# A change to a kernel

A Trainium2 kernel in raw Bass. Each change is traced through the code before it is run; then its result is given, and at the end why.

## The inputs

From the reference program:

~~~python
kernel_name = 'mk_gnn_ffn_d1_gnn_r8_d37eb0'
~~~

The reference program's inputs, by name, type and shape:

~~~text
x: float32 [6250, 256]
src: int32 [100000]
dst: int32 [100000]
L0_gnn_W1: float32 [512, 256]
L0_gnn_g1: float32 [512]
L0_gnn_b1: float32 [512]
L0_gnn_W2: float32 [256, 512]
L0_gnn_g2: float32 [256]
L0_gnn_b2: float32 [256]
L0_ffn_W1: float32 [256, 1024]
L0_ffn_b1: float32 [1024]
L0_ffn_Wg: float32 [1024, 8]
L0_ffn_bg: float32 [8]
L0_ffn_Wd: float32 [8, 1024, 256]
L0_ffn_bd: float32 [8, 256]
~~~

## The kernel

This version passes the check below. Parts that the changes do not touch are left out, as marked.

~~~python
from contextlib import ExitStack
import concourse.bass as bass
from concourse import mybir
F32, F16, I32, F32R = mybir.dt.float32, mybir.dt.float16, mybir.dt.int32, mybir.dt.float32r
I16, U8 = mybir.dt.int16, mybir.dt.uint8
ACT = mybir.ActivationFunctionType
ALU = mybir.AluOpType
AX = mybir.AxisListType
P = 128
N, C, IC, HID, NEXP, NE = 6250, 256, 512, 1024, 8, 100000
EPS = 1e-5
NT = -(-N // P)
NP_ = NT * P
LAST = N - (NT - 1) * P
KC, KI, KH = C // P, IC // P, HID // P
# ... lines 16 to 19 left out
PACK = 3
BASEONE, SHIFT = float(1 << 15), 8
ROUND = float(3 << 22)
ROLES = 3
SPAN = ((0, 2 * NT), (NT, 4 * NT), (3 * NT, 5 * NT))
# ... lines 25 to 30 left out
DENSE = (29, 30)
LAG = (3, 1)
NADJ = max(DENSE)
NG = NT - DENSE[0]
NBUILT = NT - NADJ
# ... lines 36 to 42 left out
PARTS = (6, 6, 5)
PT = len(PARTS)
BT = max(PARTS)
GR = 6
GOR = 4
# ... lines 48 to 50 left out
ROW = 8
PHASES = P // ROW
EW = 800
EPAD = EW * P
PHASE_ROWS = EPAD // P + 1
# ... lines 56 to 59 left out
T1SCALE = 2048.0
# ... lines 61 to 68 left out
def gnn_ffn_kernel(nc, x, src, dst, w1t, g1, b1, w2t, g2, b2, fw1, fb1, fwg, fbg, fwd, fbd, out, upto=99):
    with ExitStack() as ctx:
# ... lines 71 to 85 left out
        def at(name, off, shape, dt):
            return nc.alloc_sbuf_tensor_at(name, shape, dt, offset=base + off)
        R1, R2, R3, R4, R5 = 0, 52224, 102400, 152576, 177664
        END = 229368 - base
        m.at = at
        m.r1, m.r2, m.r3, m.r4, m.r5 = R1, R2, R3, R4, R5
        m.x = at("x_sb", R2, [P, NT, C], F32)
        m.table1 = at("table1", R1, [P, NT, 2 * C], F16)
# ... lines 94 to 100 stand in the diff
        m.oh_x = at("oh_x", R3 + 54016, [P, XT, P], F16)
        m.wd_at, m.rows_at = R1, R1 + 4 * NEXP * KH * C
        m.ff_at = m.rows_at + 50976
# ... lines 104 to 106 left out
        m.w1 = at("fw1_parts", m.ff_at, [P, W1ITEMS, 2, 512], F16)
        m.end = END
        take = Place(m, R5)
# ... lines 110 to 112 left out
        m.tile_tab = m.at("tile_tab", take.next, [P, 2, 64], I32)
        m.gsrc = small("gsrc", [NG, TPG], I32)
        m.gloc = small("gloc", [NG, TPG], F32)
        m.id32 = small("id32", [P], F32)
# ... lines 117 to 121 left out
        m.disP, m.rstd = m.roots[:, 0, :], m.roots[:, 1, :]
# ... lines 123 to 146 left out
        assert spare.next <= R5
# ... lines 148 to 150 left out
        m.stats2 = m.at("stats2", R5 + take.next - R5 - KI * NSB * 24, [P, KC, NT, 6], F32)
        m.work = take.next
        m.ps = ctx.enter_context(nc.psum_tensor("ps", [P, 8, 512], F32))
        m.src_pad = nc.dram_tensor("src_pad", [EPAD], I32, kind="Internal").ap()
        m.dst_pad = nc.dram_tensor("dst_pad", [EPAD], I32, kind="Internal").ap()
        m.edge_rows = nc.dram_tensor("edge_rows", [NROWS, P], I32, kind="Internal").ap()
        m.xn_dram = nc.dram_tensor("xn_dram", [NP_, 2 * C], F16, kind="Internal").ap()
# ... lines 158 to 164 stand in the diff
        args = Names()
        args.x, args.src, args.dst, args.out = x, src, dst, out
        args.w1t, args.g1, args.b1, args.w2t, args.g2, args.b2 = w1t, g1, b1, w2t, g2, b2
        args.fw1, args.fb1, args.fwg, args.fbg, args.fwd, args.fbd = fw1, fb1, fwg, fbg, fwd, fbd
        m.agg = aggregate_tensors(m)
        m.w1_raw, m.s_w1raw = at("w1_raw", R3, [P, KC, IC], F32), m.middle_sem("d_raw")
# ... lines 171 to 187 left out
        self.m, self.next = m, start
# ... lines 189 to 196 left out
def back_slot(i):
    return -i % 3
# ... lines 199 to 201 left out
    for _ in range(3):
        link(dve.tensor_tensor(t, y, y, ALU.mult))
        link(dve.scalar_tensor_tensor(t, t, -0.5, v, ALU.mult, ALU.mult))
        last = dve.scalar_tensor_tensor(y, t, 1.5, y, ALU.add, ALU.mult)
# ... lines 206 to 210 left out
def prepare(nc, m, a):
    SEG, SIGNS = 200, 8
    NS = EW // SEG
# ... lines 214 to 220 left out
    at = lambda name, off, shape, dt: m.at(name, off, shape, dt)
# ... lines 222 to 231 left out
    take = Place(m, m.r3 + 37632)
# ... lines 233 to 237 left out
    take = Place(m, m.r1 + 31232)
# ... lines 239 to 243 left out
    take = Place(m, m.work)
# ... lines 245 to 250 left out
    sel, firstm = take("sel", [P, WJ], F32), take("firstm", [P, NADJ + 1, 2], F32)
# ... lines 252 to 259 left out
    nth, lidx, gcol = take("nth", [P, NR], F32), take("lidx", [P, NR], I32), take("gcol", [P, NR], F32)
    squares, tmp = take("squares", [P, 2, NT], F32), take("rs_tmp", [P, 2, NT], F32)
# ... lines 262 to 268 stand in the diff
    s_edges, s_lrow = m.sem("a_edges"), m.sem("a_lrow")
    s_xa, s_xb, s_xtail, s_shift, s_xn, s_par = (S("a_" + n) for n in ("xa", "xb", "xtail", "shift", "xn", "par"))
    s_first, s_firstm, s_deg, s_wa, s_bs, s_rowi = (S("a_" + n) for n in ("first", "firstm", "deg", "wa", "bs", "rowi"))
    s_bc, s_col, s_idx, s_lidx, s_lsp, s_lT, s_gl = (S("a_" + n) for n in ("bc", "col", "idx", "lidx", "lsp", "lT", "gl"))
    s_over, s_overs, s_gcol, s_levels = S("a_over"), S("a_overs"), S("a_gcol"), S("a_levels")
    s_scale, s_hi, s_lo, s_out, s_gsrc = S("a_scale"), S("a_hi"), S("a_lo"), S("a_out"), S("a_gsrc")
# ... lines 275 to 289 left out
    def sync(sp):
        rows = lambda of, p0, p1: of[p0 * EW:p1 * EW].rearrange("(p n) -> p n", n=EW)
        before = lambda p0, p1: bass.AP(a.dst.tensor, p0 * EW - SEG, [[EW, p1 - p0], [1, SEG]])
# ... lines 293 to 310 left out
        to = bass.AP(m.edge_rows.tensor, P, [[EW, P], [PHASE_ROWS * P - ROW, PHASES], [1, EW]])
        sp.dma_start(to, words[:, :].unsqueeze(1).to_broadcast([P, PHASES, EW])).then_inc(s_rows, 16)
        scales[0](sp)
        sp.dma_start(m.dst_pad.rearrange("(p n) -> p n", n=EW), dst_e[:, SEG:]).then_inc(s_kept, 16)
        sp.dma_start(m.src_pad.rearrange("(p n) -> p n", n=EW), src_i[:, :]).then_inc(s_kept, 16)
        scales[6](nc, sp)
# ... lines 317 to 322 stand in the diff
        sp.wait_ge(s_par, 64)
        sp.wait_ge(s_kept, 32)
    def scalar(act):
        act.wait_ge(s_nodeh, 1)
        n = 0
        for t0, t1 in SEARCH:
            for t in range(t0, t1):
# ... lines 330 to 332 left out
                act.activation(signs[:, n % SIGNS, :], m.ps[:, NEAR[n % 4], 0:SEG], ACT.Sign, bias=nodeh[:, t:t + 1], scale=-1.0,
# ... lines 334 to 336 left out
        act.activation(m.bstart[:, :], m.ps[:, 6, 0:NT + 1], ACT.Copy).then_inc(s_bs, 1)
        def normalise(g):
            t0, t1 = STORES[g]
            for i in range(t0 + BY_DVE, t1):
                last = act.activation(m.x[:, i, :], m.x[:, i, :], ACT.Identity, bias=shift[:, i:i + 1], scale=gain[:, i:i + 1])
            last.then_inc(s_xn, 1)
        act.wait_ge(s_shift, 1)
        normalise(0)
        act.wait_ge(s_kept, 32)
        act.wait_ge(s_rows, 16)
# ... lines 347 to 352 stand in the diff
                act.activation(planes[b // 2][:, j0:j1, :], m.ps[:, KBANK[b], 0:(j1 - j0) * WP].rearrange("e (k p) -> e k p", p=WP), ACT.Copy).then_inc(s_keys, 1)
            if g == WEIGHTS:
# ... lines 355 to 359 left out
            act.wait_ge(s_xd, g + 1)
            act.wait_ge(s_xn, g + 1)
            act.activation(m.table1[:, t0:t1, :C], m.x[:, t0:t1, :], ACT.Copy).then_inc(s_hi, 1)
# ... lines 363 to 365 left out
        act.activation(m.gloc[:, :, :].rearrange("p g j -> p (g j)"), m.ps[:, 5, 0:NL], ACT.Copy).then_inc(s_gl, 1)
    def gpsimd(pool):
# ... lines 368 to 389 left out
        pool.iota(w5[:, :], [[WIN, WJ]], base=NBUILT * P + WIN // 2, channel_multiplier=HALF, allow_small_or_imprecise_dtypes=True).then_inc(s_const, 1)
# ... lines 391 to 411 left out
        for j in range(WJ):
            pool.indirect_dma_start(edges[:, j, :], None, m.edge_rows,
                                    bass.IndirectOffsetOnAxis(ap=wrow[:, j:j + 1], axis=0)).then_inc(s_edges, 16)
# ... lines 415 to 418 left out
        for c in range(NR):
            pool.indirect_dma_start(lrow[:, c, :], None, m.edge_rows,
                                    bass.IndirectOffsetOnAxis(ap=lidx[:, c:c + 1], axis=0)).then_inc(s_lrow, 16)
        pool.wait_ge(s_gsrc, 1)
        pool.wait_ge(s_out, 16 * len(STORES))
    def tensor(pe):
# ... lines 425 to 469 left out
            last = pe.matmul(m.ps[:, 7, 8 + 2 * c:10 + 2 * c], pick[:, c * P:(c + 1) * P], col[:, :], start=True, stop=True)
        last.then_inc(s_idx, 1)
# ... lines 472 to 477 stand in the diff
        for b in range(2 * PACK):
            j0, j1 = KPART[b % 2]
            if b >= 2:
                pe.wait_ge(s_lowf, b // 2)
            for j in range(j0, j1):
                ins = pe.transpose(m.ps[:, KBANK[b], (j - j0) * WP:(j - j0 + 1) * WP], (keyw, chunkf, lowf)[b // 2][:, j, :], m.id32[:WP, :WP])
# ... lines 484 to 489 stand in the diff
                for c in range(NR):
                    pe.transpose(m.ps[:, 4, c * P:(c + 1) * P], lsrc[:, c, :], m.id32[:, :])
                    last = pe.transpose(m.ps[:, 5, c * P:(c + 1) * P], lloc[:, c, :], m.id32[:, :])
                last.then_inc(s_lT, 1)
            build_group(pe, m, n)
    def vector(dve):
# ... lines 496 to 500 left out
        dve.memset(m.agg.oh_r[96:P, :, :, :], 1.0)
# ... lines 502 to 538 left out
        wide = lambda k, n: head_f[:, k, :].unsqueeze(2).to_broadcast([P, NS, n])
        dve.tensor_tensor(oh_l[:, :, :], wide(0, P), m.iota_r[:, :].unsqueeze(1).to_broadcast([P, NS, P]), ALU.is_equal).then_inc(s_oh, 1)
        high = m.iota_k[:, 0:NT].unsqueeze(1).to_broadcast([P, NS, NT])
        dve.tensor_tensor(oh_h[:, :, :], wide(1, NT), high, ALU.is_equal).then_inc(s_oh, 1)
        dve.tensor_tensor(below[:, :, :], wide(1, NT), high, ALU.is_lt).then_inc(s_oh, 1)
# ... lines 544 to 570 left out
        for s in range(2):
            half = slice(HALF * s, HALF * (s + 1))
            dve.tensor_copy(firstm[half, :, s], first[half, NBUILT:]).then_inc(s_firstm, 1)
# ... lines 574 to 602 left out
        dve.sem_inc(s_shift, 1)
# ... lines 604 to 620 left out
        dve.tensor_scalar(m.levels[0:1, 0:1], m.ps[:1, 2, 100:101], 1.0, 1.0, ALU.min, ALU.add).then_inc(s_levels, 1)
        by_half = lambda t: t[:, :, :].rearrange("e j (k h) -> e j k h", h=2)
        dve.wait_ge(s_edges, 16 * WJ)
        dve.tensor_tensor(keyw[:, :, :], halves_of(edges[:, :, :])[:, :, :, 1], w5[:, :].unsqueeze(2).to_broadcast([WP, WJ, P]), ALU.subtract).then_inc(s_keyw, 1)
# ... lines 625 to 628 left out
        for i in range(len(STORES) + 1):
            if i < len(STORES):
                for t in range(STORES[i][0], STORES[i][0] + BY_DVE):
                    last = dve.tensor_scalar(m.x[:, t, :], m.x[:, t, :], gain[:, t:t + 1], shift[:, t:t + 1], ALU.mult, ALU.add)
                last.then_inc(s_xd, 1)
# ... lines 634 to 655 left out
            if i in HOTS:
                dve.wait_ge(s_keys, 2 * PACK)
# ... lines 658 to 665 left out
        for piece in range(NPIECE):
# ... lines 667 to 672 left out
def store_table(sp, m, table, t0, t1, s_out):
    sp.dma_start(m.table_dram[t0 * P:t1 * P, :].rearrange("(t p) c -> p t c", p=P), table[:, t0:t1, :]).then_inc(s_out, 16)
class Plan:
    def __init__(self, second):
        self.nd = DENSE[second]
        self.ng = NT - self.nd
        self.dense = range(self.ng, NT)
        self.nbat = self.ng * PT
        self.blk0, self.gb0 = second * DENSE[0], second * NG
# ... lines 682 to 686 left out
    def finished(self, i):
        return [n // PT for n in self.batches(i) if n % PT == PT - 1]
def built_order():
    order, at, extra = [], [], list(range(NBUILT, NG))
# ... lines 691 to 696 left out
ORDER, PLACE = built_order()
def groups_of(step):
    if step < 0:
        return range(0)
    return range(min(GPB + AHEAD * step, GPB * NADJ), min(GPB + AHEAD * (step + 1), GPB * NADJ))
# ... lines 702 to 707 stand in the diff
assert all(not len(groups_of(i)) or groups_of(i).start >= GPB * (PLACE[i] + 1) for i in range(DENSE[0]))
assert all(groups_of(i).stop <= GPB * (PLACE[i] + 3) for i in range(DENSE[0]))
def window(w):
    half, j = divmod(w, WJ)
    return half, j, min(WIN, P - WIN * w)
def at_spot(groups, g):
    return [groups[SPOTS.index(g)]] if g in SPOTS and SPOTS.index(g) < len(groups) else []
# ... lines 715 to 721 stand in the diff
    a.idl = take("x_idl", [P, P], F16)
    a.src, a.dst = take("x_src", [P, XT], I32), take("x_dst", [P, XT], I32)
    a.loc, a.base = take("x_loc", [P, XT], F32), take("x_base", [P, 1], F32)
    a.dis, a.item = take("x_dis", [P, 1], F32), take("x_item", [P, 1], F32)
    a.blk, a.prev, a.own = take("x_blk", [P, 1], F32), take("x_prev", [P, 1], F32), take("x_own", [P, 1], F32)
    a.at, a.at_i, a.blk_i = take("x_at", [P, 1], F32), take("x_at_i", [1, 1], I32), take("x_blk_i", [1, 1], I32)
    a.cnt, a.cnt_i, a.end = take("x_cnt", [P, NT], F32), take("x_cnt_i", [P, NT], I32), take("x_end", [P, 2, NT], F32)
    a.first, a.sel, a.pick = take("x_first", [P, NT], F32), take("x_sel", [P, NT], F32), take("x_pick", [P, NT], F32)
    a.tmp = m.tmp_d
    assert take.next <= m.r5 + PACK * WJ * WP * 4
    take = Place(m, x_at)
    a.raw, a.parts, a.xshift = take("cv_raw", [P, RAWR, 512], F32), m.at("cv_parts", m.r5, [P, PARTR, 1024], F16), a.pick
    a.s_raw, a.s_put = [m.sem(f"cv_raw{q}") for q in range(RAWR)], [m.sem(f"cv_put{q}") for q in range(PARTR)]
    a.s_xs, a.s_cvhi, a.s_cvlo, a.s_zero = m.sem("cv_xs"), m.sem("cv_hi"), m.sem("cv_lo"), m.sem("cv_zero")
    a.s_abs, a.s_tail = m.sem("cv_abs"), m.sem("cv_tail")
# ... lines 737 to 743 stand in the diff
    a.s_goh, a.s_gused = S("agg_goh"), S("agg_gused")
    a.s_ghi, a.s_gev, a.s_gtp, a.s_gout = S("agg_ghi"), S("agg_gev"), S("agg_gtp"), S("agg_gout")
# ... lines 746 to 749 left out
def convert(m, a, args):
    parts = lambda n: a.parts[:, (n - NABS) % PARTR, :]
    raw = lambda n: a.raw[:, n % RAWR, :]
    def kind(n):
# ... lines 754 to 761 left out
    def load(sp, n):
# ... lines 763 to 768 left out
        if what == "abs":
            k, q = divmod(i, NEXP // 2)
            from_, to = args.fwd[2 * q:2 * q + 2, k * P:(k + 1) * P, :].rearrange("e p c -> p e c"), raw(n).rearrange("p (e c) -> p e c", c=C)
        elif what == "x":
            if i < XITEMS - 1:
                from_, to = args.x[2 * i * P:2 * (i + 1) * P, :].rearrange("(t p) c -> p t c", p=P), raw(n).rearrange("p (t c) -> p t c", c=C)
            else:
                sp.wait_ge(a.s_zero, 2)
                from_, to = args.x[(NT - 1) * P:N, :], raw(n)[:LAST, 0:C]
        elif what == "w1":
            k, half = divmod(i, 2)
            from_, to = args.fw1[k * P:(k + 1) * P, half * 512:(half + 1) * 512], raw(n)
        else:
            e, k = divmod(i, KH // 2)
            from_, to = args.fwd[e, 2 * k * P:2 * (k + 1) * P, :].rearrange("(t p) c -> p t c", p=P), raw(n).rearrange("p (t c) -> p t c", c=C)
        sp.dma_start(to, from_).then_inc(a.s_raw[n % RAWR], 16)
    def store(sp, n):
# ... lines 786 to 789 left out
        if what == "x":
            k = min(2, NT - 2 * i)
            to = m.xn_dram[2 * i * P:(2 * i + k) * P, :].rearrange("(t p) c -> p t c", p=P)
            from_ = parts(n)[:, 0:512 * k].rearrange("p (t c) -> p t c", c=512)
        else:
            to, from_ = (m.w1_dram if what == "w1" else m.wd_dram)[i, :, :], parts(n)
        sp.dma_start(to, from_).then_inc(a.s_put[(n - NABS) % PARTR], 16)
    def high(act, n):
# ... lines 798 to 804 left out
        if what == "x":
# ... lines 806 to 813 left out
            act.activation(parts(n)[:, 0:512 * k].rearrange("p (t h c) -> p t h c", h=2, c=C)[:, :, 0, :],
                           raw(n)[:, 0:C * k].rearrange("p (t c) -> p t c", c=C), ACT.Copy).then_inc(a.s_cvhi, 1)
        elif what == "w1":
            if i == 0:
                act.wait_ge(m.s_powers, 1)
            act.activation(parts(n)[:, 0:512], raw(n), ACT.Copy, scale=m.w1_scale[:, 0:1]).then_inc(a.s_cvhi, 1)
        else:
            k = i % (KH // 2)
            for t in range(2):
                last = act.activation(parts(n)[:, t * C:(t + 1) * C], raw(n)[:, t * C:(t + 1) * C], ACT.Copy,
                                      scale=m.alpha[:, 2 * k + t:2 * k + t + 1])
# ... lines 825 to 855 left out
def span(w):
    c0, c1 = SPAN[w % ROLES]
    last = WIN * (w % ROLES) + window(w)[2] - 1
    return c0, min(c1, (last // PACK + 1) * NT)
def one_hots(dve, m, n):
# ... lines 861 to 865 left out
    for i in windows_of(g):
        half, j, _ = window(i)
        w, (c0, c1) = 2 * (k - NBUILT) + half, span(i)
        dve.tensor_scalar(a.oh_r[some, n % OHR, i % ROLES, :], m.iota_r[some, :], m.keyrem[some, 1, j, w:w + 1], None, ALU.is_equal)
        last = dve.tensor_scalar(a.oh_k[some, n % OHR, i % ROLES, 0:c1 - c0], m.iota_k[some, c0:c1], m.keyrem[some, 0, j, w:w + 1],
                                 m.keyrem[some, 2, j, w:w + 1], ALU.is_equal, ALU.mult)
    last.then_inc(a.s_oh, 1)
def build_group(pe, m, n):
# ... lines 874 to 877 left out
    bank, made = m.ps[:, n % 3, :], 0
    for i in windows_of(g):
        rows, keys, (c0, c1) = a.oh_r[:, n % OHR, i % ROLES, :], a.oh_k[:, n % OHR, i % ROLES, :], span(i)
        if made > c0:
            pe.matmul(bank[:, c0:made], rows, keys[:, 0:made - c0], start=False, stop=True)
        last = pe.matmul(bank[:, made:c1], rows, keys[:, made - c0:c1 - c0], start=True, stop=i == windows_of(g)[-1])
        made = c1
    last.then_inc(a.s_build, 1)
def keep_built(act, m, n):
    a = m.agg
    q, g = divmod(n, GPB)
    if g == 0 and q >= 3:
        act.wait_ge(a.s_kept[q % 3], 16 * NPIECE * (q // 3))
    act.wait_ge(a.s_build, n + 1)
# ... lines 892 to 907 stand in the diff
    if g == 0 and q > 1:
        self_loops(dve, m, q - 1, 2)
# ... lines 910 to 913 left out
def aggregate(nc, m, args, second, table, agg, dis, lead=None):
    a = m.agg
    p = Plan(second)
    nd, ng, nbat, blk0, bat0, gb0, batches, finished = p.nd, p.ng, p.nbat, p.blk0, p.bat0, p.gb0, p.batches, p.finished
# ... lines 918 to 933 left out
    def again(eng, before, each, after=None):
# ... lines 935 to 941 left out
    def stats(dve, b):
        n = P if b < NT - 1 else LAST
        for h in range(KC):
            last = dve.bn_stats(m.stats2[:, h, b, :], agg[:, h, b * P:b * P + n])
        last.then_inc(a.s_stats, 1)
    def gather_one_hots(dve, n):
        if bat0 + n >= GOR:
            dve.wait_ge(a.s_gused, bat0 + n - GOR + 1)
        g, part = divmod(n, PT)
        for j in range(PARTS[part]):
            last = dve.tensor_scalar(m.oh_g[:, n % GOR, j, :], m.iota_r[:, :],
                                     m.gloc[:, g, part * BT + j:part * BT + j + 1], None, ALU.is_equal)
# ... lines 954 to 962 stand in the diff
                                 ALU.mult, ALU.add).then_inc(a.s_gev, 1)
    def v_main(dve):
        if second:
            cv_first(dve)
        for k in range(nd + 2):
            mine = batches(k - 1)
            groups = groups_of(k - 1) if not second else ()
            for g in range(STEPS):
# ... lines 971 to 973 left out
                if not second and k == LASTLOOP and g == STEPS - 1:
# ... lines 975 to 986 left out
                if second and g == 11:
                    if 0 <= k - 3:
                        dve.wait_ge(a.s_dout, blk0 + k - 2)
                        stats(dve, p.dense[k - 3])
                    for q in finished(k - 3):
                        dve.wait_ge(a.s_gout, gb0 + q + 1)
# ... lines 993 to 995 left out
        if second:
            dve.wait_ge(a.s_dout, blk0 + nd)
            stats(dve, p.dense[nd - 1])
            for q in finished(nd - 1):
                dve.wait_ge(a.s_gout, gb0 + q + 1)
                stats(dve, q)
    def v_again(dve):
        def before():
# ... lines 1004 to 1008 left out
            dve.wait_ge(a.s_dout, blk0 + nd)
            dve.wait_ge(a.s_gout, gb0 + ng)
# ... lines 1011 to 1021 left out
            for k in range(6):
                of, to, by = a.end[:, k % 2, :], a.end[:, 1 - k % 2, :], 1 << k
                dve.tensor_copy(to[:, 0:by], of[:, 0:by]).then_inc(a.x_end, 1)
                link(dve.tensor_tensor(to[:, by:NT], of[:, by:NT], of[:, 0:NT - by], ALU.add))
                dve.wait_ge(a.x_end, 6 * second + k + 1)
# ... lines 1027 to 1067 left out
        again(dve, before, each, after if second else None)
    def gather_batch(pe, n):
        g, part = divmod(n, PT)
        acc = m.ps[:, 5 + g % 2, :]
        if part == 0:
            if gb0 + g >= 2:
                pe.wait_ge(a.s_gev, gb0 + g - 1)
            pe.matmul(acc, m.id16[:, :], table[:, g, :], start=True, stop=False)
        pe.wait_ge(a.s_gat[n % GR], landed[n % GR] + in_slot(n))
        pe.wait_ge(a.s_goh, bat0 + n + 1)
        for j in range(PARTS[part]):
# ... lines 1079 to 1106 stand in the diff
                else:
                    pe.wait_ge(a.s_loop, NPIECE * (PLACE[i] + 1))
                    adj = m.adj[:, PLACE[i] % 3, :, :]
            mine = batches(i)
            groups = groups_of(i) if not second else ()
# ... lines 1112 to 1119 stand in the diff
                if c == 30 and i in TURNS:
                    TURNS[i](pe)
                if c in (6, 22, 38) and (6, 22, 38).index(c) < len(mine):
                    gather_batch(pe, mine[(6, 22, 38).index(c)])
# ... lines 1124 to 1130 stand in the diff
                last.then_inc(a.s_dense, 1)
    def t_again(pe):
        def each(it):
# ... lines 1134 to 1138 left out
            pe.matmul(m.ps[:, 3, :], a.idl[:, :], table[:, bass.ds(b, 1), :].rearrange("p a c -> p (a c)"), start=True, stop=False)
            for j in range(XT):
                last = pe.matmul(m.ps[:, 3, :], m.oh_x[:, j, :], m.xrows[:, j, :], start=False, stop=j == XT - 1)
            last.then_inc(a.x_mm, 1)
            pe.wait_ge(a.x_tmp, it + 1)
            for h in range(KC):
# ... lines 1145 to 1154 stand in the diff
    def a_out(act, b, at, s_tp, n, s_out):
        act.wait_ge(s_tp, n)
        act.activation(agg[:, :, b * P:(b + 1) * P], m.ps[:, 7, at:at + C].rearrange("p (h d) -> p h d", h=KC),
                       ACT.Copy).then_inc(s_out, 1)
    def a_main(act):
# ... lines 1160 to 1174 stand in the diff
                if g in (8, 9, 11, 12):
                    j = (8, 9, 11, 12).index(g)
                    for n in items(k)[j:j + 1]:
                        cv_high(act, n)
    def p_main(pool):
        if second:
            for sem in m.middle:
                pool.sem_clear(sem)
        for n in range(nbat):
            g, part = divmod(n, PT)
            if bat0 + n >= GR:
                pool.wait_ge(a.s_gused, bat0 + n - GR + 1)
            for j in range(PARTS[part]):
                pool.indirect_dma_start(m.grows[:, n % GR, j, :], None, m.table_dram,
                                        bass.IndirectOffsetOnAxis(ap=m.gsrc[:, g, part * BT + j:part * BT + j + 1], axis=0)
                                        ).then_inc(a.s_gat[n % GR], 16)
    def p_again(pool):
        def each(it):
            pool.wait_ge(a.x_idx, it * 32 + 32)
            pool.sem_inc(a.x_seen, 1)
            for j in range(XT):
# ... lines 1196 to 1214 stand in the diff
                            cv_load(sp, n + RAWR)
# ... lines 1216 to 1225 stand in the diff
                    sp.wait_ge(a.s_dense, 1 + max(i for i in range(nd) if PLACE[i] % 3 == 0))
                    sp.dma_start(m.w1_raw[:, :, :], args.w1t.rearrange("(k p) f -> p k f", p=P)).then_inc(m.s_w1raw, 16)
    def s_again(sp):
        def each(it):
# ... lines 1230 to 1232 left out
            for to, pad in ((a.src, m.src_pad), (a.dst, m.dst_pad)):
                sp.dma_start(to[:, :], pad[bass.ds(at, XT * P)].rearrange("(p j) -> p j", j=XT)).then_inc(a.x_idx, 16)
        again(sp, lambda: None, each)
    with nc.Block(no_gpsimd_drain=True) as block:
        @block.vector
        def _(dve):
# ... lines 1239 to 1243 left out
        def _(pe):
# ... lines 1245 to 1249 left out
        def _(act):
# ... lines 1251 to 1254 left out
        def _(pool):
# ... lines 1256 to 1260 left out
        def _(sp):
# ... lines 1262 to 1271 left out
def linear(nc, m, a):
    take = Place(m, m.work)
# ... lines 1274 to 1280 left out
    take = Place(m, m.r4)
# ... lines 1282 to 1285 left out
    S = m.middle_sem
# ... lines 1287 to 1315 left out
    with nc.Block(no_gpsimd_drain=True) as block:
        @block.sync
        def _(sp):
            sp.dma_start(raw2[:, :, :], a.w2t.rearrange("(k p) c -> p k c", p=P)).then_inc(s_raw2, 16)
            for t0, t1 in STORES:
                sp.wait_ge(s_tlo, t1 + 4)
                store_table(sp, m, m.table2, t0, t1, s_out)
                if t1 * P >= NP_ // 2 > t0 * P:
                    for k in range(2):
                        sp.dma_start(m.adj[:, back_slot(k), :, :], m.adj_dram[k, :, :, :]).then_inc(m.agg.s_back[back_slot(k)], 16)
            sp.wait_ge(s_out, 16 * len(STORES))
        @block.gpsimd
        def _(pool):
# ... lines 1329 to 1338 left out
            def step(i, q, k, n):
# ... lines 1340 to 1344 left out
                pool.tensor_copy(four(h_hi, q), h_all[:, :, :, bass.ds(i * P, P)]).then_inc(s_hhi, 1)
            walk2(pool, step)
        @block.vector
        def _(dve):
# ... lines 1349 to 1394 left out
            def split(i, q, n):
# ... lines 1396 to 1398 left out
                dve.tensor_tensor(four(h_lo, q), h_all[:, :, :, bass.ds(i * P, P)], four(h_hi, q).bitcast(F32), ALU.subtract).then_inc(s_split, 1)
# ... lines 1400 to 1413 left out
        def _(act):
            act.sem_inc(s_h, 4)
            act.wait_ge(s_raw, 16)
            def w_high(q):
                f0, f1 = HALVES[q]
                act.activation(w_hi[:, :, f0:f1], raw[:, :, f0:f1], ACT.Copy).then_inc(s_whi, 1)
            def high(s, par):
                act.wait_ge(s_mm, 2 * s + 2)
                act.activation(u_hi[:, par, :, :], m.agg1[:, :, cols1(s)], ACT.Copy).then_inc(s_uhi, 1)
            def evacuate(s, par):
                for q in range(2):
                    act.wait_ge(s_mm, 2 * s + (q + 1 + 4))
                    act.activation(h_of[q][:, :, cols1(s)], m.ps[:, 4 * par + 2 * q:4 * par + 2 * q + 2, 0:SB], ACT.Copy).then_inc(s_h, 1)
# ... lines 1427 to 1444 left out
            def table_high(i, bank):
                act.wait_ge(s_mm2, i + (1 + 2))
                act.activation(m.table2[:, bass.ds(i, 1), :C].rearrange("p a c -> p (a c)"), m.ps[:, bank, 0:C], ACT.Copy,
                               scale=m.dis2[:, bass.ds(i, 1)]).then_inc(s_thi, 1)
# ... lines 1449 to 1461 left out
        def _(pe):
# ... lines 1463 to 1496 left out
def finish_gnn(nc, m, a):
# ... lines 1498 to 1501 left out
    take = Place(m, m.work)
# ... lines 1503 to 1507 left out
    S = m.sem
# ... lines 1509 to 1513 left out
    done = [-(-(t0 + k) // 2) for t0, k in groups]
# ... lines 1515 to 1517 left out
    def sync(sp):
# ... lines 1519 to 1528 left out
        for q in range(len(groups) - RG):
            sp.wait_ge(s_x1, done[q])
            load(q + RG)
            if q == 3:
                sp.dma_start(gw.wg_raw[:, :, :], a.fwg.rearrange("(k p) e -> p k e", p=P)).then_inc(gw.s_par, 16)
                sp.dma_start(gw.bg[:, :], bass.AP(a.fbg.tensor, 0, [[0, P], [1, NEXP]])).then_inc(gw.s_par, 16)
        sp.dma_start(m.w1[:, :, :, :].rearrange("p n h c -> p n (h c)"), m.w1_dram.rearrange("n p f -> p n f")).then_inc(gw.s_w1, 16)
        sp.wait_ge(s_h, len(pairs))
    def gpsimd(pool, beside):
# ... lines 1538 to 1540 left out
        pool.tensor_tensor(rs2[:, :], ve2[:, :], mh[:, :KC], ALU.pow).then_inc(s_rs, 1)
# ... lines 1542 to 1547 left out
    def vector(dve, beside):
# ... lines 1549 to 1553 left out
        dve.scalar_tensor_tensor(ve2[:, :], e2[:, 0:1].to_broadcast([P, KC]), EPS, mv2[:, :, 1], ALU.mult, ALU.add).then_inc(s_ve, 1)
# ... lines 1555 to 1605 left out
    def scalar(act, beside):
# ... lines 1607 to 1612 left out
        def normalise(q):
            t0, k = groups[q]
            act.wait_ge(s_shift3, q + 1)
            for i in range(t0, t0 + k):
                act.activation(m.rows[:, i, 0:C], m.rows[:, i, 0:C], ACT.Identity, bias=shift3[:, i:i + 1], scale=rs3[:, i:i + 1]).then_inc(m.s_normed, 1)
# ... lines 1618 to 1627 left out
    def tensor(pe, beside):
        for g, (t0, k) in enumerate(pairs):
# ... lines 1630 to 1635 left out
            for i in range(k):
                acc = m.ps[:, g % 4, i * C:(i + 1) * C]
# ... lines 1638 to 1651 left out
def ffn_bounds(m, a):
    raw = m.at("w1f_abs", m.r1 + 20480, [P, KC, HID], F32)
    take = Place(m, m.r1 + 28672)
    wg_abs, babs = take("wg_abs", [P, KH, NEXP], F32), take("babs", [P, KH], F32)
    S = m.short_sem
# ... lines 1657 to 1683 left out
def ffn_powers(m):
# ... lines 1685 to 1687 left out
    def turn(pe):
        pe.wait_ge(s_low, 1)
        pe.transpose(m.ps[:1, 0, 0:P], low[:, :], m.id32[:, :])
        pe.transpose(m.ps[:1, 0, P:2 * P], m.hsum[:, :], m.id32[:, :]).then_inc(s_lowT, 1)
# ... lines 1692 to 1694 left out
    def on_vector(dve, stage):
# ... lines 1696 to 1702 left out
        if stage == 0:
            dve.wait_ge(m.agg.s_abs, NABS)
# ... lines 1705 to 1742 left out
    take = Place(m, m.work + 6144)
    g.wg_raw, g.wg = take("wg_raw", [P, KH, NEXP], F32), take("wg", [P, KH, 2 * NEXP], F16)
    g.bg = take("bgB", [P, NEXP], F32)
    g.next = take.next
    g.s_w1, g.s_par = m.sem("i_w1"), m.sem("i_par")
    return g
def gate(nc, m, a, lead):
    rows = m.rows
    wg, bg = m.gw.wg, m.gw.bg
    take = Place(m, m.gw.next)
# ... lines 1753 to 1764 left out
    limit, after, mine = take("limit", [64, NEXP], F32), take("after", [64, NEXP], F32), take("mine", [64, NEXP], F32)
    before, most, table = take("before", [64, 1], F32), take("most", [64, 1], F32), take("table", [64, 2], F32)
# ... lines 1767 to 1771 left out
    take = Place(m, m.ff_at + 8192)
# ... lines 1773 to 1783 left out
    S = m.sem
# ... lines 1785 to 1800 left out
    def blank(eng, at):
        eng.dma_start(m.sorted_h[at, :].rearrange("p (b c) -> p b c", c=C),
                      prow[:, 0:C].unsqueeze(1).to_broadcast([P, HID // C, C])).then_inc(s_padded, 16)
# ... lines 1804 to 1808 left out
        bank = 7 if p == 1 else XB
# ... lines 1810 to 1826 left out
    with nc.Block(no_gpsimd_drain=True) as block:
        @block.sync
        def _(sp):
# ... lines 1830 to 1840 left out
            for n in range(3):
                sp.wait_ge(s_hscat[n], 16 * sum(tiles(i) for i in range(NQ) if buffer_of[i] == n))
# ... lines 1843 to 1845 left out
        def _(pool):
# ... lines 1847 to 1869 left out
            def high(c):
                i, h = divmod(c, KH)
                wide = tiles(i) * P
# ... lines 1873 to 1875 left out
                pool.tensor_scalar(h_hi[:, c % HRING, 0:wide], hf[:, c % HFR, 0:wide], m.beta[:, h:h + 1], None, ALU.mult).then_inc(s_phigh, 1)
# ... lines 1877 to 1900 left out
            for n in range(3):
                pool.wait_ge(s_hscat[n], 16 * sum(tiles(i) for i in range(NQ) if buffer_of[i] == n))
# ... lines 1903 to 1905 left out
        def _(pe):
            def transpose(p):
                pe.wait_ge(m.s_normed, min(2 * p + 2, NT))
                if p >= 2:
                    pe.wait_ge(s_xt, p)
                bank = 7 if p == 1 else XB
                for j in range(pair_tiles(p)):
                    for k in range(KC):
                        last = pe.transpose(m.ps[:, bank, k * 2 * P + j * P:k * 2 * P + (j + 1) * P],
                                            rows[:, 2 * p + j, k * P:(k + 1) * P], m.id32[:, :])
                last.then_inc(s_tr, 1)
            def hidden(c):
                i, h = divmod(c, KH)
                wide = tiles(i) * P
# ... lines 1920 to 1977 left out
        def _(act):
            def xt_high(p):
# ... lines 1980 to 1982 left out
                act.activation(xt_hi[pair_cols(p)], pair_bank(p), ACT.Copy).then_inc(s_xthi, 1)
            def gelu(c):
                i, h = divmod(c, KH)
                wide = tiles(i) * P
# ... lines 1987 to 1989 left out
                act.activation(hf[:, c % HFR, 0:wide], m.ps[:, c % UB, 0:wide], ACT.Gelu, bias=m.b1f[:, h:h + 1],
                               scale=m.unscale[:, 0:1]).then_inc(s_gelu, 1)
            def high(c):
                i, h = divmod(c, KH)
                wide = tiles(i) * P
# ... lines 1995 to 1999 left out
                act.activation(h_hi[:, c % HRING, 0:wide], hf[:, c % HFR, 0:wide], ACT.Copy, scale=m.beta[:, h:h + 1]).then_inc(s_ahigh, 1)
            def keep_turned(c):
# ... lines 2002 to 2005 left out
                to, from_ = turned_views(c)
                act.activation(to, from_, ACT.Copy).then_inc(s_aturn, 1)
            def power(i):
# ... lines 2009 to 2012 left out
                act.activation(powers[:, 0:n, :], now[:, 0:n, :], ACT.Tanh, scale=0.5).then_inc(s_pow, 1)
# ... lines 2014 to 2033 left out
        def _(dve):
# ... lines 2035 to 2043 left out
            def low(c):
                i, h = divmod(c, KH)
                wide = tiles(i) * P
# ... lines 2047 to 2054 left out
            def keep_turned(c):
# ... lines 2056 to 2059 left out
                to, from_ = turned_views(c)
                dve.tensor_copy(to, from_).then_inc(s_dturn, 1)
# ... lines 2062 to 2109 left out
            def tile_table(beside):
# ... lines 2111 to 2133 left out
                dve.tensor_scalar(table[:, 1:2], table[:, 1:2], float(NEXP - 1), None, ALU.min).then_inc(s_table, 1)
# ... lines 2135 to 2137 left out
                dve.tensor_scalar(spread[:, :], m.id32[every, 0:64], twice[:, 0:1], None, ALU.mult).then_inc(s_table, 1)
                beside()
                dve.wait_ge(s_tableT, 2)
                dve.tensor_scalar(m.again[:, :], m.ps[:, XB, 0:64], lane[:, 0:1], float(NP_), ALU.is_gt, ALU.mult).then_inc(m.s_again, 1)
            def bias_parts():
# ... lines 2143 to 2150 left out
                dve.tensor_tensor(m.bd_rows[:, :, :], bd_parts[:, :].bitcast(F32).unsqueeze(1).to_broadcast([64, NEXP, C]),
                                  own[:, :].unsqueeze(2).to_broadcast([64, NEXP, C]), ALU.mult).then_inc(m.s_bdp, 1)
# ... lines 2153 to 2182 left out
BODY = 8
HB = BODY // 2
def experts(nc, m, a):
    back = m.at("back", m.rows_at, [P, HB, 4, KH, 32], F32)
    assert 4 * HB * HID <= 16 * RW * 4
    take = Place(m, m.rows_at + 24 * RW * 4)
    r = take("in_rows", [P, BODY, RW], F32)
    x1t, part, outt = (take(n, [P, HB, C], F32) for n in ("x1_rows", "part_rows", "out_rows"))
    token = take("token", [P, BODY], I32)
    assert take.next <= m.ff_at
    take = Place(m, m.ff_at + 8192)
# ... lines 2194 to 2196 left out
    S = m.sem
# ... lines 2198 to 2200 left out
    s_kept = [S(f"j_kept{q}") for q in range(BODY)]
# ... lines 2202 to 2211 left out
    def sync(sp):
        for i in range(MAXT):
# ... lines 2214 to 2218 left out
            for h in range(4):
                sp.dma_start(kept[32 * h:32 * h + 32, q, :].rearrange("p (b w) -> p b w", b=4), from_[h]).then_inc(s_kept[q], 16)
    def gpsimd(pool):
# ... lines 2222 to 2224 left out
        for i in range(MAXT):
# ... lines 2226 to 2232 left out
            pool.tensor_tensor(outt[:, q % HB, :], part[:, q % HB, :], x1t[:, q % HB, :], ALU.add).then_inc(s_out, 1)
# ... lines 2234 to 2239 left out
    def tensor(pe):
# ... lines 2241 to 2244 left out
        def step(i, q, k, n):
            e = pe.value_load(m.tile_exp[0:1, bass.ds(i, 1)], min_val=0, max_val=NEXP - 1)
            w = m.wd[:, bass.ds(e, 1), :, :, :, :].rearrange("p a k h t c -> p (a k) h t c")
            acc = m.ps[:, q % HB, 0:C]
# ... lines 2249 to 2256 left out
    def scalar(act):
        act.sem_inc(s_part, HB)
        act.wait_ge(m.s_tab, 1)
        def load_row(i, q):
            at = act.value_load(m.tile_row[0:1, bass.ds(i, 1)], min_val=0, max_val=NEXP * REG)
            act.wait_ge(s_used, i + 1)
            act.dma_start(r[:, q, :], m.sorted_rows[bass.ds(at, P), :]).then_inc(s_row[q], 16)
        def high(i, q):
            act.wait_ge(s_turn, i + 1)
            act.wait_ge(s_down, i + 1)
            act.activation(h_hi[:, q % HB, :, :].rearrange("p k (b w) -> p k b w", b=4), by_chunk(back[:, q % HB, :, :, :]), ACT.Copy).then_inc(s_high, 1)
# ... lines 2268 to 2320 left out
~~~

## The check

Each version is built for the chip and then run in the instruction-level simulator with its race detector on. The run must end, and the outputs must be finite and agree with the reference within bounds. A version can fail by a data race, a semaphore race, a deadlock, NaN or inf, wrong values, a read of memory that it has not written, or a refusal by the build. The simulator fills memory that was never written with NaN and refuses most reads of bytes that still belong to an earlier tile. The race detector takes semaphore waits and drains, with what follows from them, as order. Queue order serves between TensorE's matmuls and transposes, except in the row-tile case below; on another engine it does not order a compute instruction's write after an earlier compute instruction's read, whatever the distance. It also counts as data races, when nothing orders them, two engines on one PSUM bank and 32-partition quadrant, reads included; two matmuls from different row tiles of one tiling mode into one bank and quadrant; and two Pool instructions in which different Q7 cores both read or both write the same 16 partitions, the cores being counted from each operand's start partition. A wait on an engine's compute instruction covers its earlier compute instructions. Most reads of SBUF or PSUM bytes last written under another tensor's name are refused, padding included.

## Change 1, to the kernel above

~~~diff
--- before.py
+++ after.py
@@ -94,7 +94,7 @@
         m.table2 = at("table2", R2, [P, NT, 2 * C], F16)
         m.agg1 = at("agg1", R2, [P, KC, NP_], F32)
         m.agg2 = at("agg2", R1, [P, KC, NP_], F32)
-        m.adj = at("adj", R3, [P, 3, P, NT], F16)
+        m.adj = at("adj", R3, [P, 3, NT, P], F16)
         m.grows = at("grows", R3 + 37632, [P, GR, BT, 2 * C], F16)
         m.tmp_g = at("tmp_g", R1 + 50176, [P, 2, C], F32)
         m.xrows = at("xrows", R3 + 37632, [P, XT, 2 * C], F16)
@@ -158,7 +158,8 @@
         m.w1_dram = nc.dram_tensor("w1_dram", [W1ITEMS, P, 2 * 512], F16, kind="Internal").ap()
         m.wd_dram = nc.dram_tensor("wd_dram", [WDITEMS, P, 2 * 512], F16, kind="Internal").ap()
         m.table_dram = nc.dram_tensor("table_dram", [NP_, 2 * C], F16, kind="Internal").ap()
-        m.adj_dram = nc.dram_tensor("adj_dram", [NADJ, P, P, NT], F16, kind="Internal").ap()
+        m.adj_dram = nc.dram_tensor("adj_dram", [NADJ, P, NT, P], F16, kind="Internal").ap()
+        m.dis_dram = nc.dram_tensor("dis_dram", [NP_], F32, kind="Internal").ap()
         m.sorted_rows = nc.dram_tensor("sorted_rows", [(NEXP + 1) * REG, RW], F32, kind="Internal").ap()
         m.sorted_h = nc.dram_tensor("sorted_h", [NEXP * REG + P, HID], F32, kind="Internal").ap()
         m.s_chain, m.chained = m.sem("chain"), 0
@@ -262,7 +263,8 @@
     shift, gain = take("t1_shift", [P, NT], F32), take("t1_gain", [P, NT], F32)
     assert take.next <= m.work + 8192
     S = m.short_sem
-    s_xd = S("a_xd")
+    s_xd, s_distp, s_disrow = S("a_xd"), S("a_distp"), S("a_disrow")
+    disrow = m.at("disrow", m.r1 + 50176, [NT, P], F32)
     s_pad, s_dst, s_src, s_words, s_rows, s_kept = (S("a_" + n) for n in ("pad", "dst", "src", "words", "rows", "kept"))
     s_const, s_group, s_oh, s_hist, s_histS, s_cnt = (S("a_" + n) for n in ("const", "group", "oh", "hist", "histS", "cnt"))
     s_nodeh, s_delta, s_above, s_near, s_seen = (S("a_" + n) for n in ("nodeh", "delta", "above", "near", "seen"))
@@ -317,6 +319,8 @@
         with nc.allow_non_contiguous_dma("batch norm's parameters to partitions"):
             for to, par in ((m.bn_g1, a.g1), (m.bn_b1, a.b1), (m.bn_g2, a.g2), (m.bn_b2, a.b2)):
                 sp.dma_start(to[:, :], par.rearrange("(f p) -> p f", p=P)).then_inc(s_par, 16)
+        sp.wait_ge(s_disrow, 1)
+        sp.dma_start(m.dis_dram.rearrange("(t p) -> t p", p=P), disrow[:, :]).then_inc(m.agg.s_dis, 16)
         for t0, t1 in STORES:
             sp.wait_ge(s_lo, t1 // GT)
             store_table(sp, m, m.table1, t0, t1, s_out)
@@ -347,6 +351,9 @@
         for g, (t0, t1) in enumerate(STORES):
             if g + 1 < len(STORES):
                 normalise(g + 1)
+            if g == 0:
+                act.wait_ge(s_distp, 1)
+                act.activation(disrow[:, :], m.ps[:NT, 2, P:2 * P], ACT.Copy).then_inc(s_disrow, 1)
             for b in range(0, 4) if g == TURNED else range(4, 2 * PACK) if g == RESTS else ():
                 j0, j1 = KPART[b % 2]
                 act.wait_ge(s_keyt, b + 1)
@@ -472,6 +479,9 @@
         pe.wait_ge(s_over, 2)
         pe.matmul(m.ps[:1, 2, 100:101], over[:, 0:1], m.ones[:WP, 0:1], start=True, stop=False)
         pe.matmul(m.ps[:1, 2, 100:101], over[:NG, 1:2], m.ones[:NG, 0:1], start=False, stop=True).then_inc(s_overs, 1)
+        pe.wait_ge(s_shift, 1)
+        pe.wait_ge(s_levels, 1)
+        pe.transpose(m.ps[:NT, 2, P:2 * P], m.disP[:, :], m.id32[:, :]).then_inc(s_distp, 1)
         pe.wait_ge(s_scale, 1)
         pe.wait_ge(s_gcol, 1)
         pe.wait_ge(s_keyw, 1)
@@ -484,6 +494,7 @@
             ins.then_inc(s_keyt, 1)
         pe.wait_ge(s_levels, 1)
         pe.wait_ge(s_keys, 2 * PACK)
+        pe.wait_ge(s_disrow, 1)
         for n in range(GPB):
             if n == 4:
                 pe.wait_ge(s_lsp, 1)
@@ -702,6 +713,8 @@
 PIECES = ((0, 30, 1), (30, 75, 4), (75, 105, 6), (105, P, GPB - 1))
 NPIECE = len(PIECES)
 QUARTERS = (12, 24, 36)
+CHUNKS_OF = ((0, 13), (13, 25), (25, 37), (37, NT))
+DR = 4
 assert len(QUARTERS) == NPIECE - 1
 LASTLOOP = next(k for k in range(1, DENSE[0] + 1) if groups_of(k - 1).stop == GPB * NADJ)
 assert GPB + AHEAD * DENSE[0] >= GPB * NADJ
@@ -715,7 +728,9 @@
 def aggregate_tensors(m):
     a = Names()
     take = Place(m, m.work)
-    m.oh_g, m.tmp_d = take("oh_g", [P, GOR, BT, P], F16), take("tmp_d", [P, 2, C], F32)
+    m.oh_g = take("oh_g", [P, GOR, BT, P], F16)
+    m.disb = m.at("disb", take.next, [P, DR, P], F32)
+    m.tmp_d = take("tmp_d", [P, 2, C], F32)
     x_at = take.next
     a.oh_r, a.oh_k = take("oh_r", [P, OHR, ROLES, P], F16), take("oh_k", [P, OHR, ROLES, 3 * NT], F16)
     take = Place(m, m.r5 + PARTR * 2048)
@@ -737,7 +752,7 @@
     a.powers = ffn_powers(m)
     S = m.sem
     a.s_oh, a.s_build, a.s_adj = S("agg_oh"), S("agg_build"), S("agg_adj")
-    a.s_dense, a.s_dhi, a.s_dev, a.s_dtp, a.s_dout = S("agg_dense"), S("agg_dhi"), S("agg_dev"), S("agg_dtp"), S("agg_dout")
+    a.s_dense, a.s_dout, a.s_dis, a.s_disb = S("agg_dense"), S("agg_dout"), S("agg_dis"), [S(f"agg_disb{q}") for q in range(DR)]
     a.s_gat = [S(f"agg_gat{q}") for q in range(GR)]
     a.s_kept, a.s_back = [S(f"agg_kept{q}") for q in range(3)], [S(f"agg_back{q}") for q in range(3)]
     a.s_loop, a.s_quarter = S("agg_loop"), S("agg_quarter")
@@ -892,16 +907,16 @@
     counts = m.ps[:, n % 3, 0:KEYS].bitcast(U8).rearrange("r (g c k) -> r g k c", c=NT, k=4)
     d0 = ROLES * WIN * g
     whole, rest = divmod(min(ROLES * WIN, P - d0), PACK)
-    to = lambda at, wide, k: m.adj[:, q % 3, d0 + at:d0 + at + wide * k, :].rearrange("r (g k) c -> r g k c", k=k)
-    last = act.activation(to(0, whole, PACK), counts[:, 0:whole, 0:PACK, :], ACT.Copy)
+    to = lambda at, wide, k: m.adj[:, q % 3, :, d0 + at:d0 + at + wide * k].rearrange("r c (g k) -> r c g k", k=k)
+    last = act.activation(to(0, whole, PACK), counts[:, 0:whole, 0:PACK, :].rearrange("r g k c -> r c g k"), ACT.Copy)
     if rest:
-        last = act.activation(to(PACK * whole, 1, rest), counts[:, whole:whole + 1, 0:rest, :], ACT.Copy)
+        last = act.activation(to(PACK * whole, 1, rest), counts[:, whole:whole + 1, 0:rest, :].rearrange("r g k c -> r c g k"), ACT.Copy)
     last.then_inc(a.s_adj, 1)
 def self_loops(dve, m, q, piece):
     a = m.agg
     d0, d1, last = PIECES[piece]
     dve.wait_ge(a.s_adj, GPB * q + last + 1)
-    diag = m.adj[:, q % 3, d0:d1, ORDER[q]]
+    diag = m.adj[:, q % 3, ORDER[q], d0:d1]
     dve.tensor_tensor(diag, diag, m.id16[:, d0:d1], ALU.add).then_inc(a.s_loop, 1)
 def loops_after(dve, m, n):
     q, g = divmod(n, GPB)
@@ -954,9 +969,12 @@
         last.then_inc(a.s_goh, 1)
     def v_dense_out(dve, i):
         b = p.dense[i]
-        dve.wait_ge(a.s_dhi, blk0 + i + 1)
-        dve.scalar_tensor_tensor(m.tmp_d[:, i % 2, :], m.ps[:, 3 + i % 2, 0:C], dis[:, b:b + 1], m.tmp_d[:, i % 2, :],
-                                 ALU.mult, ALU.add).then_inc(a.s_dev, 1)
+        n = blk0 + i
+        dve.wait_ge(a.s_dense, n + 1)
+        dve.wait_ge(a.s_disb[n % DR], 16 * (n // DR + 1))
+        dve.scalar_tensor_tensor(agg[:, :, b * P:(b + 1) * P], m.ps[:, 3 + i % 2, 0:C].rearrange("p (h d) -> p h d", h=KC),
+                                 1.0 if second else 1.0 / T1SCALE, m.disb[:, n % DR, :].unsqueeze(1).to_broadcast([P, KC, P]),
+                                 ALU.mult, ALU.mult).then_inc(a.s_dout, 1)
     def v_gather_out(dve, g):
         dve.wait_ge(a.s_ghi, gb0 + g + 1)
         dve.scalar_tensor_tensor(m.tmp_g[:, g % 2, :], m.ps[:, 5 + g % 2, 0:C], dis[:, g:g + 1], m.tmp_g[:, g % 2, :],
@@ -1079,28 +1097,19 @@
             last = pe.matmul(acc, m.oh_g[:, n % GOR, j, :], m.grows[:, n % GR, j, :],
                              start=False, stop=part == PT - 1 and j == PARTS[part] - 1)
         last.then_inc(a.s_gused, 1)
-    def turn_dense(pe, b):
-        pe.wait_ge(a.s_dev, blk0 + b + 1)
-        done = gb0 + sum(len(finished(i)) for i in range(b))
-        if done:
-            pe.wait_ge(a.s_gout, done)
-        if blk0 + b >= 1:
-            pe.wait_ge(a.s_dout, blk0 + b)
-        for h in range(KC):
-            last = pe.transpose(m.ps[:, 7, h * P:(h + 1) * P], m.tmp_d[:, b % 2, h * P:(h + 1) * P], m.id32[:, :])
-        last.then_inc(a.s_dtp, 1)
     def turn_gather(pe, g, i):
         pe.wait_ge(a.s_gev, gb0 + g + 1)
-        pe.wait_ge(a.s_dout, blk0 + i)
+        if gb0 + g:
+            pe.wait_ge(a.s_gout, gb0 + g)
         for h in range(KC):
             last = pe.transpose(m.ps[:, 7, C + h * P:C + (h + 1) * P], m.tmp_g[:, g % 2, h * P:(h + 1) * P], m.id32[:, :])
         last.then_inc(a.s_gtp, 1)
     def t_main(pe):
         for i in range(nd + 1):
             if i < nd:
-                acc = m.ps[:, 3 + i % 2, :]
+                acc = m.ps[:, 3 + i % 2, 0:C]
                 if blk0 + i >= 2:
-                    pe.wait_ge(a.s_dev, blk0 + i - 1)
+                    pe.wait_ge(a.s_dout, blk0 + i - 1)
                 if second:
                     pe.wait_ge(a.s_back[back_slot(i)], 16 * (NPIECE * (i // 3) + (NPIECE if i % 3 == 2 else 1)))
                     adj = m.adj[:, back_slot(i), :, :]
@@ -1112,8 +1121,6 @@
             for c in range(NT):
                 if c % 4 == 0 and c // 4 < len(groups):
                     build_group(pe, m, groups[c // 4])
-                if c == 12 and i >= 1:
-                    turn_dense(pe, i - 1)
                 if c == 20:
                     for g in finished(i - 1):
                         turn_gather(pe, g, i)
@@ -1124,7 +1131,10 @@
                 if i == 0 and lead:
                     pe.wait_ge(lead.s_lo, c // lead.tiles + 1)
                 if i < nd:
-                    last = pe.matmul(acc, adj[:, :, c], table[:, c, :], start=c == 0, stop=c == NT - 1)
+                    for h in range(KC):
+                        for part in range(2):
+                            last = pe.matmul(acc[:, h * P:(h + 1) * P], table[:, c, part * C + h * P:part * C + (h + 1) * P], adj[:, c, :],
+                                             start=c == 0 and h == 0 and part == 0, stop=c == NT - 1 and h == KC - 1 and part == 1)
                     if second and c in QUARTERS:
                         last.then_inc(a.s_quarter, 1)
             if i < nd:
@@ -1145,10 +1155,6 @@
                 last = pe.transpose(m.ps[:, 7, h * P:(h + 1) * P], a.tmp[:, 0, h * P:(h + 1) * P], m.id32[:, :])
             last.then_inc(a.x_tp, 1)
         again(pe, lambda: None, each)
-    def a_dense_lo(act, i):
-        b = p.dense[i]
-        act.wait_ge(a.s_dense, blk0 + i + 1)
-        act.activation(m.tmp_d[:, i % 2, :], m.ps[:, 3 + i % 2, C:2 * C], ACT.Copy, scale=dis[:, b:b + 1]).then_inc(a.s_dhi, 1)
     def a_gather_lo(act, g):
         act.wait_ge(a.s_gused, bat0 + PT * (g + 1))
         act.activation(m.tmp_g[:, g % 2, :], m.ps[:, 5 + g % 2, C:2 * C], ACT.Copy, scale=dis[:, g:g + 1]).then_inc(a.s_ghi, 1)
@@ -1160,15 +1166,11 @@
         for k in range(nd + 2):
             groups = groups_of(k - 1) if not second else ()
             for g in range(STEPS):
-                if g == 0 and 0 <= k - 2 < nd:
-                    a_dense_lo(act, k - 2)
                 if g == 2:
                     for q in finished(k - 2):
                         a_gather_lo(act, q)
                 for n in at_spot(groups, g):
                     keep_built(act, m, n)
-                if g == 4 and 0 <= k - 2 < nd:
-                    a_out(act, p.dense[k - 2], 0, a.s_dtp, blk0 + k - 1, a.s_dout)
                 if g == 7:
                     for q in finished(k - 2):
                         a_out(act, q, C, a.s_gtp, gb0 + q + 1, a.s_gout)
@@ -1196,19 +1198,26 @@
                 pool.indirect_dma_start(m.xrows[:, j, :], None, m.table_dram,
                                         bass.IndirectOffsetOnAxis(ap=a.src[:, j:j + 1], axis=0)).then_inc(a.x_gat, 16)
         again(pool, lambda: None, each)
+    def load_dis(sp, i):
+        n = blk0 + i
+        if n >= DR:
+            sp.wait_ge(a.s_dout, n - DR + 1)
+        sp.dma_start(m.disb[:, n % DR, :], bass.AP(m.dis_dram.tensor, p.dense[i] * P, [[0, P], [1, P]])).then_inc(a.s_disb[n % DR], 16)
     def s_main(sp):
         if second:
             for k in range(nd + 3):
+                if k < nd:
+                    load_dis(sp, k)
                 if k == 0:
                     for n in range(RAWR):
                         cv_load(sp, n)
-                for piece, (d0, d1, _) in enumerate(PIECES):
+                for piece, (c0, c1) in enumerate(CHUNKS_OF):
                     if 2 <= k < nd:
                         if piece:
                             sp.wait_ge(a.s_quarter, (NPIECE - 1) * (k - 2) + piece)
                         elif k >= 3:
                             sp.wait_ge(a.s_dense, blk0 + k - 2)
-                        sp.dma_start(m.adj[:, back_slot(k), d0:d1, :], m.adj_dram[k, :, d0:d1, :]).then_inc(a.s_back[back_slot(k)], 16)
+                        sp.dma_start(m.adj[:, back_slot(k), c0:c1, :], m.adj_dram[k, :, c0:c1, :]).then_inc(a.s_back[back_slot(k)], 16)
                     for n in items(k - 1)[piece:piece + 1]:
                         cv_store(sp, n)
                         if n + RAWR < NITEM:
@@ -1216,10 +1225,13 @@
             for q in range(PARTR):
                 sp.wait_ge(a.s_put[q], 16 * len(range(q, NITEM - NABS, PARTR)))
         else:
+            sp.wait_ge(a.s_dis, 16)
             for q in range(NADJ):
-                for piece, (d0, d1, _) in enumerate(PIECES):
-                    sp.wait_ge(a.s_loop, NPIECE * q + piece + 1)
-                    sp.dma_start(m.adj_dram[ORDER[q] - NBUILT, :, d0:d1, :], m.adj[:, q % 3, d0:d1, :]).then_inc(a.s_kept[q % 3], 16)
+                if q < nd:
+                    load_dis(sp, q)
+                sp.wait_ge(a.s_loop, NPIECE * (q + 1))
+                for c0, c1 in CHUNKS_OF:
+                    sp.dma_start(m.adj_dram[ORDER[q] - NBUILT, :, c0:c1, :], m.adj[:, q % 3, c0:c1, :]).then_inc(a.s_kept[q % 3], 16)
             for q in range(3):
                 sp.wait_ge(a.s_kept[q], 16 * NPIECE * len(range(q, NADJ, 3)))
                 if q == 0:
~~~

### Trace

1. The diff, in order.
- `m.adj` goes from [P,3,P,NT] to [P,3,NT,P] at R3. `adj_dram` follows; `dis_dram` [6272] F32 is new.
- Prepare gains `s_distp`, `s_disrow` and `disrow` [49,128] F32 at r1+50176. SP stores it to DRAM on `s_dis`, ACT copies it from bank 2, PE transposes `disP` there, and PE waits `s_disrow` before building.
- `CHUNKS_OF` and `DR = 4` are new. `disb` [P,4,128] F32 sits at the offset of `tmp_d`. The semaphores dhi, dev and dtp go; `s_dis` and four `s_disb` come.
- `keep_built` and `self_loops` index the new layout.
- `v_dense_out` writes `agg` directly; `turn_dense` and `a_dense_lo` go.
- The dense matmul swaps its operands: four matmuls per chunk into cols 0:256 of bank 3 or 4.
- SP gains `load_dis`, and stores and reloads `adj` by chunk.

2. Sizes. NT = 49. `adj` is 3·49·128·2 = 37632 B in both layouts, so `grows` at R3+37632 still fits. `table1` is 49·512·2 = 50176 B, so `disrow` starts at its end and its 512 B stay under R2 = 52224. It does share bytes with `tmp_g`. `oh_g` is 4·6·128·2 = 6144 B. `disb` takes work+6144..8192, exactly the 2048 B of `tmp_d`.

3. `keep_built`. PIECES and GPB fit WIN = 5, so a group has 15 destinations: five words of three. The output view is [r, 49, 5, 3] with steps 128, 3, 1. The input is permuted from g k c to c g k, also [r, 49, 5, 3]. Group 8 has d0 = 120 and 8 destinations: whole = 2, rest = 2, giving [r,49,2,3] and [r,49,1,2]. Shapes agree. It is a U8 read of PSUM by ACT into SBUF, legal per the Trainium skill's PSUM page. The diagonal is now `m.adj[:, q % 3, ORDER[q], d0:d1]`, the same elements as before.

4. Dense product. Before: out[d, ch] = sum over r of adj[r,d,c]·table[r,c,ch]. Now lhsT is table[r, 128 channels] and rhs is adj[r, c, d], so out is [ch, d]. High and low parts add into the same 128 columns. Does one start suffice for two column halves? The first matmul (c=0, h=0, part=0) clears the bank's bits. The h=1 first matmul finds clear bits and overwrites; its low part adds. That is the PSUM page's first idiom. No other group is open in that bank. Closed.

5. `v_dense_out`: in0 is PSUM [P,2,128], in1 is `disb` broadcast to [P,2,128], the output is `agg[:, :, b*P:(b+1)*P]`. One PSUM input, legal. `dis_dram[t*128+p]` = disP[p,t], matching node order. The factor is 1/2048 first and 1 second, agreeing with T1SCALE provided the `dis` arguments, set in lines left out, carry it in the same way.

6. Bank and agg order. PE at i≥2 waits `s_dout` blk0+i-1, so block i-2, the bank's last tenant, is read out. The old x in R2 is read by DVE's low parts and overwritten by `agg1`. DVE first waits `s_dense`, PE waited `lead.s_lo` through c = 48, and the low parts waited `s_hi`. Closed, even without a barrier. The second pass's `stats` waits `s_dout` blk0+k-2 on DVE itself. The call site of `v_dense_out` is left out; the old ACT partner ran at k-2, which makes block k-3 complete at the preceding k. No self-wait on that reading.

7. `disb` ring. Load n waits `s_dout >= n-3`, so block n-4 is consumed. n=4 waits 1. For n=29 (second, i=0), slot 1 was loaded at 1,5,...,25 and now 29: 8 loads, and DVE waits 16·(7+1) = 128. At n=58, slot 2 holds loads 2..58: 15, wait 16·15. Counts match, with one load in flight per semaphore.

8. Deadlock in the first pass? SP at q waits s_dout q-3 and then s_loop 4(q+1). Building q+3 in that slot needs the store of q, hence block q-4 out. The asserts put building q+3 at PLACE[i] ≥ q+1, far after. Load i needs only adj i-1 built, which precedes block i's output. Second: load k follows the pieces of k-1, which ask for s_quarter 3(k-3)+3, PE's block k-3. DVE needs it only after block k. No cycle.

9. Chunk reloads. Quarters 12, 24, 36 match chunk ends 13, 25, 37. Slot -k%3 was last used by block k-3, and piece 0 waits `s_dense` blk0+k-2, exactly blocks to k-3. Later pieces follow on SP. `s_back` still gets 4 per reload. The whole-slot loads in `linear` have matching shapes. The stores now wait s_loop 4(q+1), all four diagonals, needed because a chunk crosses every destination; `s_kept` still gets 64 per adjacency.

10. `turn_gather` now waits s_gout gb0+g, so ACT has read the previous gather from bank 7. For g=1 that is 1; for the second pass's g=0 it is 20, reached. ACT's `a_out` of g-1 depends only on PE steps before this one.

11. `disP` to DRAM. PE waits `s_shift`, a bare `sem_inc`, and also `s_levels`, attached to a later DVE instruction and covering earlier ones. DVE's read of bank 2 col 100 is over by then. ACT waits `s_distp`; PE waits `s_disrow` before groups reach bank 2. Could KBANK contain bank 2? Its line is left out. Cycle? ACT at g=0 waits PE, PE waits levels, levels waits `s_overs`, issued by PE just before. `keyw` comes later on DVE. No cycle in the printed lines.

12. `disrow` against `tmp_g`. SP alone waits `s_dis`. ACT's first `a_gather_lo` waits `s_gused` 3. If batches start at step 3, as LAG = (3,1) suggests, PE has by then waited s_dout ≥ 2, which DVE raised after s_disb, issued after s_dis 16. That chain closes. The body of `batches` is left out.

13. `disb` against prepare's temporaries below work+8192. No barrier is printed between prepare and the first pass. SP has waited the last `s_lo`, which covers DVE's and ACT's reads of gain and shift through `s_xd`, `s_xn` and `s_hi`. Smaller ones such as `lidx` and `gcol` may lie there; their offsets are left out. In `again`, `tmp_d` is written after s_dout blk0+nd, with every load consumed.

14. Weighing: layouts, counts and bank order all close. The riskiest new access is the early DMA into `disb`, should prepare's temporaries lie there; it follows the last `sp.wait_ge(s_lo, t1 // GT)`. Next is `disrow` under `tmp_g`, held by PE's `s_dout` wait. No printed line shows a fault; a data race in the hidden overlaps is the main remaining doubt. A pass is forecast.

Verdict before the run: it passes the check (chance of passing: 71 in 100).

### Result

The version passed the check. It also gave the right result on a Trainium2 chip.

## Why change 1 passed

A near version failed with a data race:

~~~text
PsumBankConflict: PSUM bank conflict (core 0): DVE READ(ps) and the earlier PE WRITE(ps) both use PSUM bank 2, partitions 0-31, and nothing orders them: the earlier instruction is PE instruction #430 and engine DVE is only synchronized with PE instructions through #429.
Prior Instruction I-3859 :  PE Matmult wait:S[a_shift]>=1 out=[dt.float32@ps_set+1152:[[4096, 49], [1, 128]]] in=[dt.float32@id32_65_set:[[128, 128], [1, 128]], dt.float32@roots_70_set:[[98, 128], [1, 49]]] start_tensor_calc=True stop_tensor_calc=True is_transpose=True tile_size=(128, 64) tile_position=(0, 0)  update:S[a_distp]++1
[cut]
~~~

From that version to this one:

~~~diff
--- before.py
+++ after.py
@@ -481,4 +481,5 @@
         pe.matmul(m.ps[:1, 2, 100:101], over[:NG, 1:2], m.ones[:NG, 0:1], start=False, stop=True).then_inc(s_overs, 1)
         pe.wait_ge(s_shift, 1)
+        pe.wait_ge(s_levels, 1)
         pe.transpose(m.ps[:NT, 2, P:2 * P], m.disP[:, :], m.id32[:, :]).then_inc(s_distp, 1)
         pe.wait_ge(s_scale, 1)
@@ -1134,5 +1135,5 @@
                         for part in range(2):
                             last = pe.matmul(acc[:, h * P:(h + 1) * P], table[:, c, part * C + h * P:part * C + (h + 1) * P], adj[:, c, :],
-                                             start=c == 0 and part == 0, stop=c == NT - 1 and part == 1)
+                                             start=c == 0 and h == 0 and part == 0, stop=c == NT - 1 and h == KC - 1 and part == 1)
                     if second and c in QUARTERS:
                         last.then_inc(a.s_quarter, 1)
~~~

The easiest place to break was the new transpose of `disP` into `m.ps[:NT, 2, P:2 * P]`. It shares PSUM bank 2 and partitions 0-31 with the cell that DVE reads for `m.levels`, `m.ps[:1, 2, 100:101]`. The columns are disjoint, but the check and the Trainium skill's PSUM page both judge two engines by bank and quadrant, reads included.

The added `pe.wait_ge(s_levels, 1)` holds the transpose until that read has completed. The near version had only `pe.wait_ge(s_shift, 1)`, which DVE raises before it reaches the read. Its message names PE instruction #430, writing `ps_set+1152`, which is bank 2 column 128 (2·512 + 128), and updating `a_distp`. DVE was synchronized only through #429, likely the `s_overs` matmul. The DVE reader is likely the `m.levels` instruction; the message does not name it.

The other differing line also matters. With `start=c == 0 and part == 0`, the h=1 start clears the bits of the h=0 columns in the same bank. The c=1, h=0 matmul would then overwrite the c=0 sum. By the PSUM page that gives wrong values with no error. The near run stopped at the race, so this fault is not run. Here one start per block, `c == 0 and h == 0 and part == 0`, avoids it.

The trace in hindsight. Step 11 decided it: it orders the DVE read of bank 2 before the transpose through `s_levels`. Step 4 closes the second risk, the single start over both column halves. The pass settles, for this version, the doubts left on unprinted lines: the scale carried by the `dis` arguments (5), the call site of `v_dense_out` (6), `KBANK` (11), the body of `batches` (12), and any prepare temporaries under `disb` (13). Steps 12 and 13 rested partly on those lines, and step 12 on a reading of `LAG`.

To carry over. When a PE write is added to a PSUM bank and quadrant that another engine reads at other columns, look for a wait that covers that read, since a semaphore raised earlier on the reading engine does not cover it. When one accumulation is split into column halves of one bank that are open at once, check that only the first matmul issued there has `start`.
